# A change to a kernel

A Trainium2 kernel in raw Bass. Each change is traced through the code before it is run; then its result is given, and at the end why.

## The inputs

From the reference program:

~~~python
kernel_name = 'mk_adaln_ffn_d4_seqx_r8_621cd3'
~~~

The reference program's inputs, by name, type and shape:

~~~text
x: float32 [4, 256, 256]
fside_BxSxS_0: float32 [4, 256, 256]
cond_512: float32 [4, 64]
L0_cond_w: float32 [256]
L0_cond_u: float32 [256]
L0_ffn_gate_weight: float32 [128, 256]
L0_ffn_gate_up_proj: float32 [48, 192, 256]
L0_ffn_down_proj: float32 [48, 256, 96]
L0_ffn_old_to_new: int32 [128]
L1_cond_w: float32 [256]
L1_cond_u: float32 [256]
L1_ffn_router_w: float32 [8, 256]
L1_ffn_wg: float32 [8, 256, 176]
L1_ffn_wu: float32 [8, 256, 176]
L1_ffn_wd: float32 [8, 176, 256]
L1_ffn_sg: float32 [256, 352]
L1_ffn_su: float32 [256, 352]
L1_ffn_sd: float32 [352, 256]
L2_cond_w: float32 [256]
L2_cond_u: float32 [256]
L2_ffn_gate_w: float32 [14, 256]
L2_ffn_cls_w: float32 [14, 256]
L2_ffn_extra_scale: float32 [14]
L2_ffn_extra_bias: float32 [14]
L2_ffn_wg: float32 [14, 176, 256]
L2_ffn_wu: float32 [14, 176, 256]
L2_ffn_wd: float32 [14, 256, 176]
L2_ffn_sg: float32 [352, 256]
L2_ffn_su: float32 [352, 256]
L2_ffn_sd: float32 [256, 352]
L3_cond_w: float32 [256]
L3_cond_u: float32 [256]
L3_ffn_gate_weight: float32 [16, 256]
L3_ffn_fc_up_blocks_scale: float32 [16, 16, 128]
L3_ffn_fc_up_global_scale: float32 [1]
L3_ffn_fc_down_blocks_scale: float32 [16, 8, 256]
L3_ffn_fc_down_global_scale: float32 [1]
L3_ffn_fc_up_qweights: int32 [16, 256, 128]
L3_ffn_fc_down_qweights: int32 [16, 128, 256]
~~~

## The kernel

This version passes the check below. Parts that the changes do not touch are left out, as marked.

~~~python
from contextlib import ExitStack
import concourse.bass as bass
from concourse import mybir
P = 128
NB, NT, C = 4, 256, 256
TOK = NB * NT
KT = C // P
HALF = TOK // 2
TT = TOK // P
TH = TT // 2
NL = 4
TD = 64
UNITS = KT * NB
E0, KEPT, CAP, I0 = 128, 48, 96, 96
E1, I1, SH1 = 8, 176, 352
E2, I2, SH2 = 14, 176, 352
# ... lines 17 to 19 left out
CH = [CH0, -(-(E1 * I1 + SH1) // P), (E2 * I2 + SH2) // P]
EG, AG, BG = 4, 32, 3
assert EG * AG == P and AG * BG == CAP and EG * I0 == BG * P
NGR = KEPT // EG
# ... lines 24 to 27 left out
NE = [0, E1, E2, E3]
# ... lines 29 to 31 left out
KG = [0, 2 * (E1 + 1), 2 * (E2 + 1), 2 * E3]
# ... lines 33 to 35 left out
GW = [E0, E1, 2 * E2, E3]
# ... lines 37 to 41 left out
RC = E2 * I2
RBASE = [0, RC - E1 * I1, 0]
EARLY = RBASE[1] // P
Q0 = [0, UNITS + NGR, UNITS + NGR + 5]
QN = [0, 5, 7]
SHQ = [0]
for _l, _n in ((1, E1 * I1), (2, E2 * I2)):
    SHQ.append(SHQ[-1] + (_n + SH1 - 1) // P - _n // P + 1 + len(SHW))
assert Q0[2] + QN[2] == NL * UNITS and 4 * QN[1] <= BK[1] and 4 * QN[2] <= BK[2]
MAGIC = 12582912.0
assert I1 == I2 and SH1 == SH2 and TT * max(GW[1:]) <= 224
F32, F32R, BF16, I32 = mybir.dt.float32, mybir.dt.float32r, mybir.dt.bfloat16, mybir.dt.int32
U16 = mybir.dt.uint16
ALU = mybir.AluOpType
ACT = mybir.ActivationFunctionType
AX = mybir.AxisListType.X
def wait(eng, sem, value):
    if not isinstance(value, int) or value > 0:
        eng.wait_ge(sem, value)
def unpacked(layer, b):
    e = 2 * (b // 4) + b % 4 + 2 * QN[1] * (layer - 1)
    return e if layer < 3 and b % 4 < 2 and b < 4 * QN[layer] and e < E3 else None
def build(nc, xT, fT, cond, wu, o2n_row, o2n_col, gwT, rconst, gscale, wglu, wq, s_up, s_down, sel3,
          ident, tri, iota, out):
    with ExitStack() as ctx:
        def sb(name, shape, dt=F32):
            return ctx.enter_context(nc.sbuf_tensor(name, shape, dt))
        def sem(name):
            return ctx.enter_context(nc.semaphore(name))
        x = sb("x", [P, KT, TOK])
        cnd = sb("cnd", [P, KT, TOK])
        R = sb("R", [P, NL * UNITS, NT])
        fs = sb("fs", [P, UNITS, NT])
        ek = sb("ek", [P, UNITS, NT])
        ekv = sb("ekv", [P, UNITS, NT])
        fwd = sb("fwd", [P, 2, 2, NT])
        bwd = sb("bwd", [P, 2, 2, NT])
        dif = sb("dif", [P, 2, 2, NT])
        te = sb("te", [P, NB, TD])
        tfs = sb("tfs", [P, NB])
        tf = sb("tf", [P, NB])
        tdec = sb("tdec", [P, NB])
        wus = sb("wus", [P, NL, 2, KT])
        wexp = sb("wexp", [P, NL, KT])
        decay = sb("decay", [P, NL * UNITS])
        oscale = sb("oscale", [P, NL * UNITS])
        gws = sb("gws", [P, KT, sum(GW)])
        v8 = sb("v8", [P, TT, 8])
        r8 = sb("r8", [P, 4, TT])
        iota_s = sb("iota_s", [P, E0])
        iota16 = sb("iota16", [P, P], BF16)
        tri16 = sb("tri16", [P, P], BF16)
# ... lines 94 to 99 stand in the diff
        wsd = sb("wsd", [P, len(SHW), C])
        rcs = sb("rcs", [P, 2, E2])
        gsc = sb("gsc", [P, 2])
        ident_s = sb("ident_s", [P, P])
        minus_s = sb("minus_s", [P, P])
        with ExitStack() as layer0:
            def sb0(name, shape, dt=F32):
                return layer0.enter_context(nc.sbuf_tensor(name, shape, dt))
            wup = sb0("wup", [P, 2, 2 * KT, BG * P])
            wdn = sb0("wdn", [I0, 2, EG, C])
            xg = sb0("xg", [P, XG, C])
            xT_g = sb0("xT_g", [P, 2, KT, EG, CAP])
            a0 = sb0("a0", [I0, 2, 2, CAP])
            hT = sb0("hT", [I0, 2, EG, CAP])
            iota_tok = sb0("iota_tok", [P, TOK])
            L = sb0("L", [P, NCH, NV])
            seen = sb0("seen", [P, NCH])
            tokf = sb0("tokf", [P, NCH])
            idx = sb0("idx", [P, NCH], I32)
            gate0 = sb0("gate0", [P, NCH])
            with ExitStack() as routing:
                def sbr(name, shape, dt=F32):
                    return routing.enter_context(nc.sbuf_tensor(name, shape, dt))
                ctok = sbr("ctok", [P, TT, C])
                tri_s = sbr("tri_s", [P, P])
                o2n_ci = sbr("o2n_ci", [P, 1], I32)
                o2n_c = sbr("o2n_c", [P, 1])
                remap = sbr("remap", [P, KEPT])
                remap16 = sbr("remap16", [P, KEPT], BF16)
                miss = sbr("miss", [P, KEPT])
                gwn = sbr("gwn", [P, C])
                gwp = sbr("gwp", [P, KT, KEPT])
                row = sbr("row", [P, P])
                mask4 = sbr("mask4", [P, EG])
                lg0 = sbr("lg0", [P, TT, KEPT])
                mk0 = sbr("mk0", [P, TT, KEPT])
                ex0 = sbr("ex0", [P, TT, KEPT])
                sel16 = sbr("sel16", [P, TT, KEPT], BF16)
                blk_f = sbr("blk_f", [P, TT, KEPT])
                blk16 = sbr("blk16", [P, TT, KEPT], BF16)
                off16 = sbr("off16", [P, TT, KEPT], BF16)
# ... lines 141 to 155 left out
        with ExitStack() as tables:
# ... lines 157 to 162 left out
            lg = sbt("lg", [P, TT, 3 * E3])
# ... lines 164 to 196 left out
        r_ps = ctx.enter_context(nc.psum_tensor("r_ps", [P, 512], F32))
# ... lines 198 to 204 left out
        logits_ready, lgt, rexp, chosen2, pos2_done = (sem("logits_ready"), sem("lgt"), sem("rexp"),
# ... lines 206 to 220 left out
        y_in, fin_done, wkv_done = [sem("y_in0"), sem("y_in1")], sem("fin_done"), sem("wkv_done")
# ... lines 222 to 226 left out
        dif_ready, scan_ready, num_ready, R_ready = (sem("dif_ready"), sem("scan_ready"),
# ... lines 228 to 250 left out
        def batches(tensor, hf):
            return tensor[:, 0:UNITS, :].rearrange("p (k b) n -> p k (b n)", k=KT
# ... lines 253 to 256 left out
        def unit(tensor, q):
            return tensor[:, bass.ds(q, 1), :].rearrange("p a n -> p (a n)")
        def unit_back(tensor, q):
            return unit(tensor, q)[:, ::-1]
        @block.sync
        def _(sp):
            def load_group(g):
                s = g % 2
                wait(sp, u0_done, 2 * (g - 1))
# ... lines 266 to 269 left out
                wait(sp, d0_done, BG * (g - 1))
# ... lines 271 to 273 left out
            sp.dma_start(batches(fs, 0), fT.rearrange("k p n -> p k n")[:, :, 0:HALF]).then_inc(in_fs[0], 16)
# ... lines 275 to 277 left out
            for dst, src in ((o2n_ci[:, :], o2n_col),
                             (rcs[:, :, :].rearrange("p a n -> p (a n)"),
                              rconst.to_broadcast([P, 2 * E2])),
# ... lines 281 to 283 left out
            sp.dma_start(batches(fs, 1), fT.rearrange("k p n -> p k n")[:, :, HALF:TOK]
# ... lines 285 to 306 left out
            def load_shared(layer):
                first = NE[layer] * I1
                wait(sp, shd_done, NSH * (layer - 1))
# ... lines 310 to 328 left out
            def load_block(layer, b):
                n = B0[layer] + b
                w = n % WB
                wait(sp, bd_done, n - WB + 1)
# ... lines 333 to 343 left out
            def load_q(e):
                s = e % 2
                wait(sp, w3o_ready, e - 1)
# ... lines 347 to 400 left out
        def _(pe):
# ... lines 402 to 424 left out
            def wkv_sums(o):
                q, buf = UNIT0[o], o % 2
                bank = y_ps[:, buf, 1, :]
# ... lines 428 to 430 left out
                wait(pe, R_ready, 3 * (o - 1))
                pe.wait_ge(eukv_ready, o + 1)
                add(num, ident_s, dif[:, buf, 0, :], True, False)
                add(den, ident_s, unit(R, q), False, False)
                pe.wait_ge(scan_ready, o + 1)
                add(num, minus_s, unit(ekv, q), False, False)
                add(den, minus_s, unit(ek, q), False, False)
                add(bank, ident_s, fwd[:, buf, :, :].rearrange("p f n -> p (f n)"), False, False)
                add(bank, ident_s, bwd[:, buf, :, :].rearrange("p f n -> p (f n)"), False, True
# ... lines 440 to 450 left out
            def turn_c(layer, hf):
                wait(pe, ctok_ready, 4 * layer + 2 * hf)
# ... lines 453 to 480 left out
            def turn_x(g, b):
                j = g * BG + b
                pe.wait_ge(xg_in[j % XG], 16 * (j // XG + 1))
                wait(pe, xT_ready, j)
# ... lines 485 to 488 left out
            def up0(g, pair):
# ... lines 490 to 493 left out
                wait(pe, hT_ready, 2 * g + pair)
# ... lines 495 to 503 left out
            def down0(g):
# ... lines 505 to 507 left out
                for b in range(BG):
                    if b == 0:
                        wait(pe, o_lo_ready, BG * g - 1)
                    if b == 2:
                        wait(pe, o_lo_ready, BG * g)
# ... lines 513 to 553 left out
            def shared_gate(layer, k):
# ... lines 555 to 561 left out
                wait(pe, sha_ready, gk_)
# ... lines 563 to 566 left out
            def shared_up(layer, k):
                j, hf = k // 2, k % 2
                gk_, m, tok = NSH * (layer - 1) + k, SHW[k // 2], slice(hf * HALF, (hf + 1) * HALF)
                wait(pe, shh_ready, gk_)
# ... lines 571 to 584 left out
            def block_turn(layer, b):
                n = B0[layer] + b
                pe.wait_ge(xs_in[n % XB], 16 * (n // XB + 1))
                wait(pe, xs_ready, n)
                wait(pe, bht_ready, min(n - 2, B0[layer] + BK[layer]) if b >= 2 else B0[layer])
# ... lines 590 to 593 left out
            def block_up(layer, b, e):
# ... lines 595 to 597 left out
                wait(pe, bh_ready, n - 1)
# ... lines 599 to 615 left out
            def turn_h(layer, b):
# ... lines 617 to 619 left out
                wait(pe, bht_ready, n)
# ... lines 621 to 627 left out
            def block_down(layer, b, e):
# ... lines 629 to 631 left out
                wait(pe, o_ready, n)
# ... lines 633 to 721 left out
                    if b + 2 < BK[layer]:
                        block_turn(layer, b + 2)
                    if b + 1 < BK[layer]:
                        block_up(layer, b + 1, after)
                    turn_h(layer, b)
                    if b:
                        block_down(layer, b - 1, before)
                block_down(layer, BK[layer] - 1, this)
                if shared:
                    for k in range(SHEAD, NSH):
                        shared_gate(layer, k)
                        shared_up(layer, k)
                        if k > SHEAD:
                            shared_down(layer, k - 1)
                    shared_down(layer, NSH - 1)
                for hf in range(2):
                    final(layer, hf)
        @block.scalar
        def _(act):
            def sigmoid_x(layer, hf):
                for m in range(KT):
                    if layer:
                        act.wait_ge(x_ready, 4 * (layer - 1) + 2 * hf + m + 1)
                    elif hf == m == 0:
                        act.wait_ge(in_x, 16)
                    act.activation(blk(cnd, hf, m), blk(x, hf, m), ACT.Sigmoid).then_inc(sig_ready, 1)
            def route_exp(hf):
                act.wait_ge(shifted, hf + 1)
                act.activation(ex0[:, of_half(hf), :], lg0[:, of_half(hf), :], ACT.Exp).then_inc(exp0_ready, 1)
            def route_rows(hf):
                act.wait_ge(chosen0, hf + 1)
                act.activation(V[:, hf, 0, :, :], sel16[:, of_half(hf), :], ACT.Copy, scale=row1[:, 0:1])
                for i in range(TH):
                    ins = act.activation(V[:, hf, 1, i, :], sel16[:, hf * TH + i, :], ACT.Copy,
                                         scale=float(P * (hf * TH + i)))
                ins.then_inc(V_ready, 1)
            def store_c(layer, hf):
                for n in range(TH // 2):
                    act.wait_ge(ctok_turned, 4 * layer + 2 * hf + n + 1)
                    i = hf * TH + 2 * n
# ... lines 762 to 771 stand in the diff
                act.activation(ex[:, :, 0:n], lg[:, :, 0:n], ACT.Exp).then_inc(rexp, 1)
            def shared_silu(layer, k):
                n, m = NSH * (layer - 1) + k, SHW[k // 2]
                act.wait_ge(shg_done, n + 1)
                wait(act, shh_ready, n - 1)
                act.activation(act_sh[0:m, k % 2, :], u_ps[0:m, :], ACT.Silu).then_inc(sha_ready, 1)
            def bank2(n):
                return u_ps if n % 2 == 0 else g_ps[:, 0, :]
            def block_move(layer, b):
                n = B0[layer] + b
                act.wait_ge(xs_turned, n + 1)
                wait(act, bu_done, n - 1)
                act.activation(xT_s[:, n % 2, :, :].rearrange("p k n -> p (k n)"), r_ps[:, 0:KT * P], ACT.Copy
                               ).then_inc(xs_ready, 1)
            def block_act(layer, b):
                n = B0[layer] + b
                act.wait_ge(bu_done, n + 1)
                wait(act, bh_ready, n - 1)
                m, f = (I1, ACT.Silu) if layer < 3 else (I3, ACT.Relu)
                act.activation(a_s[:, n % 2, 0:m], bank2(n)[:, 0:m], f).then_inc(ba_ready, 1)
            def move_h(layer, b):
                n = B0[layer] + b
                act.wait_ge(bt_done, n + 1)
                wait(act, bd_done, n - 1)
                m, k = (IH, 2) if layer < 3 else (P, 1)
                act.activation(hT_s[0:m, n % 2, 0:k, :].rearrange("p h n -> p (h n)"),
                               r_ps[0:m, KT * P:(KT + k) * P], ACT.Copy).then_inc(bht_ready, 1)
            def block_out(layer, b):
                n = B0[layer] + b
                act.wait_ge(bd_done, n + 1)
                wait(act, y_out[n % OB], 16 * (n // OB))
                act.activation(o_s[:, n % OB, :], g_ps[:, 1, n % 2 * C:(n % 2 + 1) * C], ACT.Copy
                               ).then_inc(o_ready, 1)
            def gate_diagonals(layer, i):
                if i == 0:
                    act.wait_ge(gk_ready, layer)
                for j in range(2):
                    ins = act.activation(diag[:, j, i, :], ident_s[:, :], ACT.Copy, scale=gk[:, j, i:i + 1])
                if i == TT - 1:
                    ins.then_inc(diag_ready, 1)
            def scale_w3(e):
                act.wait_ge(deq_ready, e + 1)
                wait(act, w3_in[e % 2], 16 * (e // 2))
# ... lines 815 to 819 left out
            def exp_uk(layer):
                act.wait_ge(uk_more, layer)
                e = R[:, layer * UNITS:(layer + 1) * UNITS, :]
                act.activation(e, e, ACT.Exp).then_inc(euk_ready, 1)
            def move_x(g, b):
                j = g * BG + b
                act.wait_ge(xg_turned, j + 1)
                if b == 0:
                    wait(act, u0_done, 2 * (g - 1))
# ... lines 829 to 831 left out
            def silu0(g, pair):
                act.wait_ge(u0_done, 2 * g + pair + 1)
                wait(act, hT_ready, 2 * g + pair - 1)
                bank = u_ps[0:I0, 0:4 * CAP].rearrange("p (e q n) -> p e q n", e=2, q=2)
                act.activation(a0[:, pair, :, :], bank[:, :, 0, :], ACT.Silu).then_inc(a0_ready, 1)
            def out_hi(g, b):
                j = g * BG + b
                act.wait_ge(d0_done, j + 2 if b == 0 else j + 1)
                wait(act, comb_done, j - BG + 1)
                act.activation(o_hi[:, b, :], g_ps[:, b // 2, b % 2 * C:(b % 2 + 1) * C], ACT.Copy,
                               scale=gate0[:, j:j + 1]).then_inc(o_hi_ready, 1)
            act.wait_ge(in_wu, 16)
            act.activation(wexp[:, :, :], wus[:, :, 0, :], ACT.Exp).then_inc(act_done, 1)
            act.wait_ge(act_done, 1)
            act.activation(wexp[:, :, :], wexp[:, :, :], ACT.Exp, scale=-1.0).then_inc(wexp_ready, 1)
            act.wait_ge(tf_ready, 1)
            act.activation(tf[:, :], tfs[:, :], ACT.Exp, scale=-1.0).then_inc(tf_ready, 1)
            for hf in range(2):
                act.wait_ge(kmin_ready, hf + 1)
                act.activation(batches(ek, hf), batches(ek, hf), ACT.Exp).then_inc(ek_ready, 1)
                act.wait_ge(uk_ready, hf + 1)
                act.activation(batches(R, hf), batches(R, hf), ACT.Exp).then_inc(euk_ready, 1)
            for hf in range(2):
                sigmoid_x(0, hf)
            act.wait_ge(gwt_done, 1)
            act.activation(gwn[:, :], r_ps[:, 0:C], ACT.Copy).then_inc(gwn_ready, 1)
            act.wait_ge(gwp_done, 1)
            act.activation(gwp[:, :, :].rearrange("p k e -> p (k e)"), u_ps[:, 0:KT * KEPT], ACT.Copy
                           ).then_inc(gwp_ready, 1)
            for hf in range(2):
                store_c(0, hf)
                route_exp(hf)
                route_rows(hf)
            for layer in range(1, NL):
                exp_uk(layer)
            for b in range(BG):
                move_x(0, b)
            act.wait_ge(gate0_ready, 1)
            for g in range(NGR):
                for b in range(BG):
                    if g + 1 < NGR:
                        move_x(g + 1, b)
                    if b < 2:
                        silu0(g, b)
                for b in range(BG):
                    out_hi(g, b)
            for layer in range(1, NL):
                shared = layer < 3
# ... lines 880 to 889 stand in the diff
                if shared:
                    for k in range(SHEAD):
                        shared_silu(layer, k)
                block_move(layer, 0)
                block_move(layer, 1)
                block_act(layer, 0)
                for b in range(BK[layer]):
                    if b + 2 < BK[layer]:
                        block_move(layer, b + 2)
                    if b + 1 < BK[layer]:
                        block_act(layer, b + 1)
                    move_h(layer, b)
                    if b:
                        block_out(layer, b - 1)
                    if b < TT:
                        gate_diagonals(layer, b)
                    e = unpacked(layer, b)
                    if e is not None:
                        scale_w3(e)
                block_out(layer, BK[layer] - 1)
                if shared:
                    for k in range(SHEAD, NSH):
                        shared_silu(layer, k)
        @block.vector
        def _(dve):
            count = [0]
            def link(ins):
                count[0] += 1
                ins.then_inc(dve_done, 1)
                dve.wait_ge(dve_done, count[0])
            def scans(q, src_q, buf):
                dec = decay[:, bass.ds(q, 1)].to_broadcast([P, NT])
                for n, src in enumerate((ekv, ek)):
                    dve.tensor_tensor_scan(fwd[:, buf, n, :], dec, unit(src, src_q), 0.0, ALU.mult, ALU.add)
                    last = dve.tensor_tensor_scan(bwd[:, buf, n, ::-1], dec, unit_back(src, src_q), 0.0,
                                                  ALU.mult, ALU.add)
                last.then_inc(scan_ready, 1)
            def invert(o, buf, sums=None):
                dve.wait_ge(num_ready, o + 1)
                den = fwd[:, buf, 1, :]
# ... lines 930 to 933 left out
            def ratio(o, q, buf, sums=None):
                dve.wait_ge(R_ready, o * 3 + 2)
                dve.scalar_tensor_tensor(out=unit(R, q), in0=fwd[:, buf, 0, :] if sums is None else sums[:, 0:NT],
                                         scalar=oscale[:, bass.ds(q, 1)], in1=fwd[:, buf, 1, :],
# ... lines 938 to 942 left out
            dve.tensor_scalar(batches(ek, 0), batches(fs, 0), 30.0, None, ALU.min).then_inc(kmin_ready, 1)
            dve.wait_ge(in_wu, 16)
            def add_u0(hf):
                for kt in range(KT):
                    units = half_units(hf, kt)
                    ins = dve.tensor_scalar(R[:, units, :], fs[:, units, :], wus[:, 0, 1, kt:kt + 1], 30.0,
                                            ALU.add, ALU.min)
                ins.then_inc(uk_ready, 1)
            def weigh(hf):
                dve.wait_ge(ek_ready, hf + 1)
                link(dve.tensor_tensor(batches(ekv, hf), batches(ek, hf), batches(fs, hf), ALU.mult))
            add_u0(0)
            dve.wait_ge(tf_ready, 2)
            link(dve.tensor_scalar(tf[:, :], tf[:, :], 1.0, None, ALU.add))
            link(dve.reciprocal(tf[:, :], tf[:, :]))
            link(dve.tensor_scalar(tdec[:, :], tf[:, :], 0.5, 0.5, ALU.mult, ALU.add))
# ... lines 959 to 964 left out
            link(dve.tensor_scalar(oscale[:, :].rearrange("p (a b) -> p a b", b=NB),
                                   tf[:, :].unsqueeze(1).to_broadcast(shape), 0.2, 0.8,
# ... lines 967 to 974 left out
            def router0_tables():
# ... lines 976 to 984 left out
                dve.tensor_reduce(row1[:, :], row[:, :], AX, ALU.add)
                link(dve.tensor_scalar(remap[:, :], iota_s[:, 0:KEPT], o2n_c[:, 0:1], None, ALU.is_equal))
                dve.tensor_copy(remap16[:, :], remap[:, :]).then_inc(tables_ready, 1)
                link(dve.tensor_scalar(row1[:, :], row1[:, :], 1.0, None, ALU.add))
                dve.tensor_scalar(spare[:, :], iota_s[:, 0:BK[3]], float(P), float(2 * TOK), ALU.mult, ALU.add)
                for j in range(2):
                    cols = slice(j * TT, (j + 1) * TT)
                    dve.tensor_scalar(code[:, 0, cols], row1[:, 0:1].to_broadcast([P, TT]), 2.0, j - 1.0,
# ... lines 993 to 995 left out
                link(dve.tensor_scalar(spare[:, :], spare[:, :], row1[:, 0:1], None, ALU.add))
# ... lines 997 to 1001 left out
            for o in range(UNITS // 2 - 1):
# ... lines 1003 to 1005 left out
                if o == 0:
                    dve.wait_ge(in_fs[1], 16)
                    dve.tensor_scalar(batches(ek, 1), batches(fs, 1), 30.0, None, ALU.min
# ... lines 1009 to 1011 left out
            finish0(UNITS // 2 - 1)
            def cond(layer, hf):
                for m in range(KT):
                    dve.wait_ge(sig_ready, 4 * layer + 2 * hf + m + 1)
                    q = layer * UNITS + m * NB + hf * NB // 2
                    dve.tensor_tensor(blk(cnd, hf, m), blk(cnd, hf, m),
                                      R[:, q:q + NB // 2, :].rearrange("p a n -> p (a n)"), ALU.mult
# ... lines 1019 to 1029 left out
            def softmax_parts(layer, src, n):
                link(dve.tensor_reduce(r8[:, 0, :], src, AX, ALU.max))
                dve.tensor_tensor(lg[:, :, 0:n], src, spread(r8[:, 0, :], n), ALU.subtract
                                  ).then_inc(lgt, 1)
                dve.wait_ge(rexp, [0, 1, 3, 4][layer])
# ... lines 1035 to 1037 left out
            def choose(src, n):
                order = iota_s[:, 0:n].unsqueeze(1).to_broadcast([P, TT, n])
                for j in range(2):
# ... lines 1041 to 1047 left out
                    if j == 0:
                        left = lg[:, :, 0:n]
# ... lines 1050 to 1075 left out
            def slots(layer):
# ... lines 1077 to 1082 left out
                link(dve.tensor_tensor(nb[:, 1, 0:n], incl[:, 0:n], nb[:, 0, 0:n], ALU.subtract))
                at = lg[:, :, 0:n]
# ... lines 1085 to 1106 left out
                link(dve.tensor_tensor(less[:, 0:k, 0:n], incl[:, 0:n].unsqueeze(1).to_broadcast([P, k, n]),
                                       iota_s[:, 0:k].unsqueeze(2).to_broadcast([P, k, n]), ALU.is_le))
                link(dve.tensor_reduce(bef[:, 0:k], less[:, 0:k, 0:n], AX, ALU.add))
                dve.tensor_scalar(be[:, 0:k], bef[:, 0:k], float(n - 1), None, ALU.min).then_inc(be_ready, 1)
            def read_lists2(layer):
                k = BK[layer]
                o = 224 + (TT + 1) * E3
                dve.wait_ge(lists2_done, layer)
                link(dve.tensor_reduce(took[:, 0:k], r_ps[:, o:o + 2 * k].rearrange("p (v k) -> p k v", v=2), AX, ALU.add))
                link(dve.tensor_scalar(half_t[:, 0:k], took[:, 0:k], 0.5, -0.75, ALU.mult, ALU.add))
                link(dve.tensor_scalar(half_t[:, 0:k], half_t[:, 0:k], MAGIC, None, ALU.add))
                dve.tensor_scalar(idx_g[:, 0:k], half_t[:, 0:k], -MAGIC, 0.0, ALU.add, ALU.max).then_inc(idxg_ready, 1)
                link(dve.tensor_scalar(empty[:, 0:k], took[:, 0:k], 0.5, None, ALU.is_lt))
                link(dve.tensor_tensor(empty[:, 0:k], empty[:, 0:k], spare[:, 0:k], ALU.mult))
                link(dve.tensor_tensor(took[:, 0:k], took[:, 0:k], empty[:, 0:k], ALU.add))
                dve.tensor_scalar(idx_s[:, 0:k], took[:, 0:k], -1.0, None, ALU.add).then_inc(idx2_ready, 1)
            def shared_product(layer, k):
                n, m = NSH * (layer - 1) + k, SHW[k // 2]
                dve.wait_ge(sha_ready, n + 1)
                dve.wait_ge(shu_done, n + 1)
                wait(dve, shd_done, n - 1)
                dve.tensor_tensor(h_sh[0:m, k % 2, :], act_sh[0:m, k % 2, :], g_ps[0:m, 0, :], ALU.mult
                                  ).then_inc(shh_ready, 1)
            def block_hidden(layer, b):
                n = B0[layer] + b
                wait(dve, bt_done, n - 1)
                bank = u_ps if n % 2 == 0 else g_ps[:, 0, :]
                dve.wait_ge(ba_ready, n + 1)
                if layer < 3:
                    dve.tensor_tensor(h_s[:, n % 2, :], a_s[:, n % 2, :], bank[:, I1:2 * I1], ALU.mult
                                      ).then_inc(bh_ready, 1)
                else:
                    a = a_s[:, n % 2, 0:P]
                    dve.tensor_tensor(h_s[:, n % 2, 0:P], a, a, ALU.mult).then_inc(bh_ready, 1)
            def unpack(e):
                s = e % 2
                dve.wait_ge(q_in[s], 16 * (2 + KT) * (e // 2 + 1))
                dve.scalar_tensor_tensor(out=raw_s[:, s, :], in0=raw_q[:, s, :], scalar=-8.0, in1=raw_s[:, s, :],
                                         op0=ALU.add, op1=ALU.mult).then_inc(deq_ready, 1)
            def wkv_part(q, ph):
                buf, dec = q % 2, decay[:, q:q + 1].to_broadcast([P, NT])
# ... lines 1148 to 1160 stand in the diff
                    link(dve.reciprocal(den, den))
                    dve.scalar_tensor_tensor(out=unit(R, q), in0=num, scalar=oscale[:, q:q + 1], in1=den,
                                             op0=ALU.mult, op1=ALU.mult).then_inc(wkv_done, 1)
                    dve.wait_ge(wkv_done, q - Q0[1] + 1)
            def magnitude(dst, src):
                return dve.scalar_tensor_tensor(out=dst, in0=src, scalar=-1.0, in1=src, op0=ALU.mult,
                                                op1=ALU.max)
            def route_choose(hf):
                half = of_half(hf)
                dve.wait_ge(logits0_done, hf + 1)
                link(dve.tensor_tensor(lg0[:, half, :], y_ps[:, 0, hf, 0:TH * KEPT].rearrange("p (i e) -> p i e", e=KEPT),
                                       miss[:, :].unsqueeze(1).to_broadcast([P, TH, KEPT]), ALU.add))
                for i in range(TT)[half]:
                    ins = dve.max(v8[:, i, :], lg0[:, i, :])
                link(ins)
                for i in range(TT)[half]:
                    ins = dve.match_replace(mk0[:, i, :], v8[:, i, :], lg0[:, i, :], MARK)
                link(ins)
                dve.tensor_scalar(sel16[:, half, :], mk0[:, half, :], MARK, None, ALU.is_equal).then_inc(chosen0, 1)
                dve.tensor_tensor(lg0[:, half, :], lg0[:, half, :],
                                  v8[:, half, 0:1].to_broadcast([P, TH, KEPT]), ALU.subtract).then_inc(shifted, 1)
            def route_gates(hf):
                half = of_half(hf)
                dve.wait_ge(exp0_ready, hf + 1)
                e, left = ex0[:, half, :], lg0[:, half, :]
                link(dve.scalar_tensor_tensor(out=e, in0=mk0[:, half, :], scalar=MARK, in1=e,
                                              op0=ALU.is_equal, op1=ALU.mult))
                link(dve.tensor_reduce(r8[:, 2, half], e, AX, ALU.add))
                link(dve.reciprocal(r8[:, 3, half], r8[:, 2, half]))
                link(dve.tensor_tensor(e, e, r8[:, 3, half].unsqueeze(2).to_broadcast([P, TH, KEPT]), ALU.mult))
                link(dve.tensor_copy(V[:, hf, 2, :, :], e))
                link(dve.tensor_tensor(left, e, V[:, hf, 2, :, :], ALU.subtract))
                link(dve.tensor_copy(V[:, hf, 3, :, :], left))
                link(dve.tensor_tensor(V[:, hf, 4, :, :], left, V[:, hf, 3, :, :], ALU.subtract))
            def route_slots(hf):
                half = of_half(hf)
                dve.wait_ge(pos_done, hf + 1)
                p = y_ps[:, 1, hf, 0:TH * KEPT].rearrange("p (i e) -> p i e", e=KEPT)
                b = blk_f[:, half, :]
                link(dve.tensor_scalar(b, p, AG - 0.5, None, ALU.is_gt))
                link(dve.scalar_tensor_tensor(out=b, in0=p, scalar=2 * AG - 0.5, in1=b, op0=ALU.is_gt, op1=ALU.add))
# ... lines 1202 to 1205 left out
                wait(dve, lists_done, hf)
# ... lines 1207 to 1217 left out
                ins.then_inc(AB_ready, 1)
            def read_lists():
                n = NCH * NV // 2
                dve.wait_ge(lists_done, 2)
                mask = mask4[:, :].unsqueeze(1).to_broadcast([P, n, EG])
                for k, bank in enumerate((u_ps, r_ps)):
                    ins = dve.tensor_tensor(M[:, k * n:(k + 1) * n, :],
                                            bank[:, 0:n * EG].rearrange("p (k e) -> p k e", e=EG), mask, ALU.mult)
                link(ins)
                link(dve.tensor_reduce(L[:, :, :].rearrange("p j v -> p (j v)"), M[:, :, :], AX, ALU.add))
                link(dve.tensor_tensor(seen[:, :], L[:, :, 0], L[:, :, 1], ALU.add))
                dve.tensor_scalar(tokf[:, :], seen[:, :], -1.0, None, ALU.add)
                dve.tensor_scalar(idx[:, :], seen[:, :], -1.0, 0.0, ALU.add, ALU.max).then_inc(idx_ready, 1)
                link(dve.tensor_tensor(gate0[:, :], L[:, :, 3], L[:, :, 4], ALU.add))
                dve.tensor_tensor(gate0[:, :], gate0[:, :], L[:, :, 2], ALU.add).then_inc(gate0_ready, 1)
                dve.wait_ge(gate0_ready, 1)
            def place_tokens(g, b):
                j = g * BG + b
                wait(dve, comb_done, j - BG + 1)
                dve.tensor_scalar(P1[:, b, :], iota_tok[:, :], tokf[:, j:j + 1], None, ALU.is_equal
                                  ).then_inc(P1_ready, 1)
            def hidden0(g, pair):
                dve.wait_ge(a0_ready, 2 * g + pair + 1)
                wait(dve, d0_done, BG * (g - 1))
                bank = u_ps[0:I0, 0:4 * CAP].rearrange("p (e q n) -> p e q n", e=2, q=2)
                dve.tensor_tensor(hT[:, g % 2, 2 * pair:2 * pair + 2, :], a0[:, pair, :, :], bank[:, :, 1, :],
                                  ALU.mult).then_inc(hT_ready, 1)
            def out_lo(g, b):
                j = g * BG + b
                dve.wait_ge(o_hi_ready, j + 2 if b == 0 else j + 1)
                dve.scalar_tensor_tensor(out=o_lo[:, b, :], in0=g_ps[:, b // 2, b % 2 * C:(b % 2 + 1) * C],
                                         scalar=gate0[:, j:j + 1], in1=o_hi[:, b, :].bitcast(F32),
                                         op0=ALU.mult, op1=ALU.subtract).then_inc(o_lo_ready, 1)
            def router(layer):
                n = NE[layer]
                rp = r_ps[:, 0:TT * GW[layer]].rearrange("p (i e) -> p i e", i=TT)
                dve.wait_ge(logits_ready, layer)
                if layer == 1:
                    softmax_parts(1, rp, n)
                    choose(ex[:, :, 0:n], n)
# ... lines 1258 to 1263 stand in the diff
                    link(dve.reciprocal(r8[:, 3, :], r8[:, 1, :]))
                    link(dve.tensor_tensor(ex[:, :, 0:n], ex[:, :, 0:n], spread(r8[:, 3, :], n), ALU.mult))
                    link(dve.tensor_tensor(lg[:, :, E2:2 * E2], ex[:, :, 0:n],
                                           rcs[:, 1:2, :].to_broadcast([P, TT, n]), ALU.add))
                    choose(lg[:, :, E2:2 * E2], n)
                    link(dve.tensor_tensor(ex[:, :, 0:n], ex[:, :, 0:n],
                                           rcs[:, 0:1, :].to_broadcast([P, TT, n]), ALU.mult))
                    link(dve.tensor_scalar(ex[:, :, 0:n], ex[:, :, 0:n], 1.0, None, ALU.add))
                    gates_of(ex[:, :, 0:n], n, False)
                else:
                    a, b, z = (lg[:, :, j * n:(j + 1) * n] for j in range(3))
                    dve.tensor_scalar(a, rp, 0.0, None, ALU.min)
                    link(dve.tensor_copy(z, rp))
                    dve.scalar_tensor_tensor(out=b, in0=z, scalar=-1.0, in1=z, op0=ALU.mult, op1=ALU.min)
                    link(dve.tensor_reduce(r8[:, 0, :], a, AX, ALU.max))
                    dve.tensor_tensor(a, a, spread(r8[:, 0, :], n), ALU.subtract).then_inc(lgt, 1)
                    dve.wait_ge(rexp, 4)
                    link(dve.tensor_scalar(ex[:, :, n:2 * n], ex[:, :, n:2 * n], 1.0, None, ALU.add))
                    link(dve.reciprocal(ex[:, :, n:2 * n], ex[:, :, n:2 * n]))
                    link(dve.tensor_tensor(ex[:, :, 0:n], ex[:, :, 0:n], ex[:, :, n:2 * n], ALU.mult))
                    dve.tensor_reduce(r8[:, 1, :], ex[:, :, 0:n], AX, ALU.add)
                    choose(ex[:, :, 0:n], n)
                    gates_of(ex[:, :, 0:n], n, True)
            weigh(1)
            cond(0, 0)
            missing()
            scans0(4)
            route_choose(0)
            finish0(4)
            scans0(5)
            route_gates(0)
            finish0(5)
            scans0(6)
            route_slots(0)
            finish0(6)
            scans0(7)
            finish0(7)
            cond(0, 1)
            route_choose(1)
            route_gates(1)
# ... lines 1304 to 1306 left out
            for g in range(NGR):
                q = UNITS + g
                hidden0(g, 0)
                scans(q, q % UNITS, q % 2)
# ... lines 1311 to 1319 left out
            q = UNITS + NGR - 1
# ... lines 1321 to 1325 left out
            for layer in range(1, NL):
# ... lines 1327 to 1338 left out
                for b in range(BK[layer]):
                    block_hidden(layer, b)
                    if layer < 3 and b < 4 * QN[layer]:
                        wkv_part(Q0[layer] + b // 4, b % 4)
# ... lines 1343 to 1353 left out
        def _(pool):
            def wkv_dif(o, q, src_q, buf):
                e, dv, d = unit(R, q), dif[:, buf, 0, :], dif[:, buf, 1, :]
                pool.tensor_tensor(d, e, unit(ek, src_q), ALU.subtract).then_inc(dif_ready, 1)
                pool.wait_ge(dif_ready, (o - UNITS) * 2 + 1)
                pool.tensor_tensor(dv, d, unit(fs, src_q), ALU.mult).then_inc(dif_ready, 1)
            def wkv_sum(o, buf):
                pool.wait_ge(scan_ready, o + 1)
                pool.wait_ge(dif_ready, (o - UNITS) * 2 + 2)
                s = fwd[:, buf, :, :].rearrange("p f n -> p (f n)")
                pool.tensor_tensor(s, s, bwd[:, buf, :, :].rearrange("p f n -> p (f n)"), ALU.add
                                   ).then_inc(sum_ready, 1)
                pool.wait_ge(sum_ready, o - UNITS + 1)
                pool.tensor_tensor(s, s, dif[:, buf, :, :].rearrange("p f n -> p (f n)"), ALU.add
                                   ).then_inc(num_ready, 1)
            def euk_v(o):
                if o == UNITS // 2:
                    pool.wait_ge(euk_ready, 2)
                wait(pool, num_ready, o - 1)
                pool.tensor_tensor(dif[:, o % 2, 0, :], unit(R, UNIT0[o]), unit(fs, UNIT0[o]), ALU.mult
# ... lines 1374 to 1379 left out
            def add_u(layer):
                for kt in range(KT):
                    q = layer * UNITS + kt * NB
                    ins = pool.tensor_scalar(R[:, q:q + NB, :], fs[:, kt * NB:(kt + 1) * NB, :],
                                             wus[:, layer, 1, kt:kt + 1], 30.0, ALU.add, ALU.min)
                ins.then_inc(uk_more, 1)
            def gather(g, b):
                j = g * BG + b
                wait(pool, xg_turned, j - XG + 1)
# ... lines 1389 to 1392 left out
            for o in range(UNITS):
                euk_v(o)
                if o == 1:
                    tables()
                if o == 3:
                    pool.wait_ge(in_fs[1], 16)
                if o in (3, 5, 7):
                    add_u(o // 2)
            pool.wait_ge(idx_ready, 1)
            pool.wait_ge(ctab_in, 32)
            for g in range(2):
                for b in range(BG):
                    gather(g, b)
            for g in range(NGR):
                q = UNITS + g
                if q % UNITS == 0:
                    pool.wait_ge(euk_ready, 2 + q // UNITS)
                pool.wait_ge(num_ready, q - 1)
                wkv_dif(q, q, q % UNITS, q % 2)
                for b in range(BG):
                    if g + 2 < NGR:
                        gather(g + 2, b)
                    if b == 1:
                        wkv_sum(q, q % 2)
            def gather2(layer, b):
                n = B0[layer] + b
                wait(pool, xs_turned, n - XB + 1)
                pool.indirect_dma_start(out=xs[:, n % XB, :], out_offset=None, in_=ctab,
                                        in_offset=bass.IndirectOffsetOnAxis(ap=idx_g[:, b:b + 1], axis=0)
                                        ).then_inc(xs_in[n % XB], 16)
            def scatter2(layer, b):
                n = B0[layer] + b
                pool.wait_ge(o_ready, n + 1)
                pool.indirect_dma_start(out=ybuf, out_offset=bass.IndirectOffsetOnAxis(ap=idx_s[:, b:b + 1], axis=0),
                                        in_=o_s[:, n % OB, :], in_offset=None).then_inc(y_out[n % OB], 16)
            pool.wait_ge(euk_ready, 1 + NL)
            pool.wait_ge(num_ready, Q0[1])
            for layer in range(1, NL):
                pool.wait_ge(idxg_ready, layer)
                pool.wait_ge(ctab_in, 32 * (layer + 1))
                for b in range(XB):
                    gather2(layer, b)
# ... lines 1435 to 1444 stand in the diff
                        scatter2(layer, b - 1)
                scatter2(layer, BK[layer] - 1)
def constants():
    import numpy as np
    sels = []
    for n_exp, inter, shared, chunks in ((KEPT, I0, 0, CH[0]), (E1, I1, SH1, CH[1]), (E2, I2, SH2, CH[2])):
        rows = n_exp + (shared > 0)
        s = np.zeros((P, chunks * P), np.float32)
        for e in range(n_exp + (shared > 0)):
            cols = slice(e * inter, (e + 1) * inter) if e < n_exp else slice(e * inter, e * inter + shared)
            s[e, cols] = 1.0
            s[rows + e, cols] = 1.0
        sels.append(s.reshape(P, chunks, P).transpose(1, 0, 2))
    sel3 = np.zeros((E3, KG[3], P), np.float32)
    for e in range(E3):
        sel3[e, [e, E3 + e], :] = 1.0
    tri = np.triu(np.ones((P, P), np.float32), 1)
    iota = np.tile(np.arange(E0, dtype=np.float32), (P, 1))
    return sels, sel3, np.eye(P, dtype=np.float32), tri, iota
def pack_glu(gate, up, down, sel, chunks):
    import numpy as np
    pad = chunks * P - gate.shape[1]
    gate, up = (np.pad(a, ((0, 0), (0, pad))) for a in (gate, up))
    down = np.pad(down, ((0, pad), (0, 0)))
    gu = [a.reshape(KT, P, chunks, P).transpose(2, 1, 0, 3).reshape(chunks, P, KT * P) for a in (gate, up)]
    return np.concatenate(gu + [sel, down.reshape(chunks, P, C)], axis=2)
def kernel(**inputs):
    import numpy as np
    import concourse.bacc as bacc
    from concourse import mybir as _mybir
    from concourse.bass_utils import run_bass_kernel_spmd
    a = {k: np.asarray(v) for k, v in inputs.items()}
    sels, sel3, ident, tri, iota = constants()
    def rows(w):
        return w.reshape(-1, C).T
    def cols(w):
        return w.transpose(0, 2, 1).reshape(-1, C)
    gu = a["L0_ffn_gate_up_proj"]
    packs = [pack_glu(rows(gu[:, :I0]), rows(gu[:, I0:]), cols(a["L0_ffn_down_proj"]), sels[0], CH[0])]
    flat = {n: a["L1_ffn_" + n].transpose(1, 0, 2).reshape(C, -1) for n in ("wg", "wu")}
    packs.append(pack_glu(np.concatenate([flat["wg"], a["L1_ffn_sg"]], 1),
# ... lines 1486 to 1519 left out
~~~

## The check

Each version is built for the chip and then run in the instruction-level simulator with its race detector on. The run must end, and the outputs must be finite and agree with the reference within bounds. A version can fail by a data race, a semaphore race, a deadlock, NaN or inf, wrong values, a read of memory that it has not written, or a refusal by the build. The simulator fills memory that was never written with NaN and refuses most reads of bytes that still belong to an earlier tile.

## Change 1, to the kernel above

~~~diff
--- before.py
+++ after.py
@@ -94,6 +94,7 @@
         ones16 = sb("ones16", [P, P], BF16)
         ones_f = sb("ones_f", [P, E3])
         row1 = sb("row1", [P, 1])
+        scrap = sb("scrap", [P, 1])
         spare = sb("spare", [P, BK[3]])
         code = sb("code", [P, 2, 2 * TT], BF16)
         wsu = sb("wsu", [P, 2 * KT, SH1])
@@ -762,10 +763,12 @@
                     dst = (ctok2 if layer else ctok)[:, i:i + 2, :]
                     act.activation(dst, g_ps[:, n, :].rearrange("p (i c) -> p i c", c=C), ACT.Copy
                                    ).then_inc(ctok_ready, 1)
-            def scores_silu(layer):
+            def scores_sigmoid(layer):
                 act.wait_ge(logits_ready, layer)
                 scores = r_ps[:, 0:TT * 2 * E2].rearrange("p (i e) -> p i e", i=TT)
-                act.activation(lg[:, :, E2:2 * E2], scores[:, :, E2:2 * E2], ACT.Silu).then_inc(rexp, 1)
+                act.activation(lg[:, :, E2:2 * E2], scores[:, :, E2:2 * E2], ACT.Sigmoid).then_inc(rexp, 1)
+            def table_of(function):
+                act.activation(scrap[:, :], tf[:, 0:1], function)
             def router_exp(layer):
                 n = 2 * E3 if layer == 3 else NE[layer]
                 act.wait_ge(lgt, layer)
@@ -880,10 +883,12 @@
                 sigmoid_x(layer, 0)
                 sigmoid_x(layer, 1)
                 if layer == 2:
-                    scores_silu(layer)
+                    scores_sigmoid(layer)
+                    table_of(ACT.Exp)
                     store_c(layer, 0)
                     router_exp(layer)
                 else:
+                    table_of(ACT.Exp)
                     router_exp(layer)
                     store_c(layer, 0)
                 store_c(layer, 1)
@@ -1148,13 +1153,17 @@
                 num, den = fwd[:, buf, 0, :], fwd[:, buf, 1, :]
                 both = fwd[:, buf, :, :].rearrange("p f n -> p (f n)")
                 if ph < 2:
+                    dv, d = dif[:, buf, 0, :], dif[:, buf, 1, :]
+                    if ph == 0:
+                        link(dve.tensor_tensor(d, unit(R, q), unit(ek, q % UNITS), ALU.subtract))
+                    else:
+                        dve.tensor_tensor(dv, d, unit(fs, q % UNITS), ALU.mult)
                     src = (ekv, ek)[ph]
                     dve.tensor_tensor_scan(fwd[:, buf, ph, :], dec, unit(src, q % UNITS), 0.0, ALU.mult, ALU.add)
                     link(dve.tensor_tensor_scan(bwd[:, buf, ph, ::-1], dec, unit_back(src, q % UNITS), 0.0,
                                                 ALU.mult, ALU.add))
                 elif ph == 2:
                     link(dve.tensor_tensor(both, both, bwd[:, buf, :, :].rearrange("p f n -> p (f n)"), ALU.add))
-                    dve.wait_ge(dif_ready, (q - UNITS) * 2 + 2)
                     link(dve.tensor_tensor(both, both, dif[:, buf, :, :].rearrange("p f n -> p (f n)"), ALU.add))
                     link(dve.tensor_scalar(den, den, 1e-8, None, ALU.max))
                 else:
@@ -1258,6 +1267,7 @@
                     gates_of(ex[:, :, 0:n], n, True)
                 elif layer == 2:
                     dve.wait_ge(rexp, 2)
+                    link(dve.tensor_tensor(lg[:, :, E2:2 * E2], rp[:, :, n:2 * n], lg[:, :, E2:2 * E2], ALU.mult))
                     link(dve.tensor_tensor(lg[:, :, 0:n], rp[:, :, 0:n], lg[:, :, E2:2 * E2], ALU.mult))
                     link(magnitude(lg[:, :, 0:n], lg[:, :, 0:n]))
                     softmax_parts(2, lg[:, :, 0:n], n)
@@ -1435,10 +1445,6 @@
                 for b in range(BK[layer]):
                     if b and b + XB - 1 < BK[layer]:
                         gather2(layer, b + XB - 1)
-                    if layer < 3 and b < 4 * QN[layer] and b % 4 == 0:
-                        q = Q0[layer] + b // 4
-                        wait(pool, wkv_done, q - Q0[1] - 1)
-                        wkv_dif(q, q, q % UNITS, q % 2)
                     if b == 0:
                         pool.wait_ge(idx2_ready, layer)
                     else:
~~~

### Trace

1. Hunks in order.
 - Allocation: new persistent SBUF tensor `scrap`, [P, 1] F32.
 - Scalar functions: `scores_silu` becomes `scores_sigmoid`, with the same source `r_ps`, the same destination `lg[:, :, E2:2*E2]` and the same `rexp` increment. New `table_of` reads `tf[:, 0:1]` and writes `scrap`, with no semaphore.
 - Scalar layer loop: layer 2 runs sigmoid, `table_of(ACT.Exp)`, `store_c`, `router_exp`; layers 1 and 3 run `table_of` before `router_exp`.
 - `wkv_part`: phase 0 now computes `d` on Vector with a link, phase 1 computes `dv` with no link, and phase 2 loses its `dif_ready` wait.
 - `router(2)`: one added linked multiply, `rp[:, :, n:2n]` by `lg[:, :, E2:2*E2]`, in place.
 - GpSimd loop: the `wkv_dif` block and its `wkv_done` wait are removed.

2. `scrap` costs 4 bytes per partition, apart from any padding. The total cannot be formed because many allocations are left out, so no space claim follows. Nothing reads `scrap`, and its first access is a write.

3. `table_of` reads `tf[:, 0:1]`. Who wrote it, and is that ordered before Scalar reads it? Scalar writes `tf` with Exp and increments `tf_ready`. Vector waits `tf_ready` 2, then writes `tf` through `link(dve.tensor_scalar(tf...1.0...))` and `link(dve.reciprocal(tf...))`. `table_of` first runs in layer 1, after Scalar has passed `act.wait_ge(shifted, hf + 1)` and `act.wait_ge(chosen0, hf + 1)`. Those increments come from Vector instructions issued after the linked `tf` writes, so the read is ordered. Lines 959 to 964 and 967 to 974 are left out, but they too come before `route_choose` on Vector. The values are a reciprocal of 1 + exp, so they lie in (0, 1] and their Exp is finite.

4. The three `table_of` calls write the same `scrap`. Is that an unordered write pair? All are on the Scalar queue, which the Trainium skill's PSUM page calls strict FIFO. Between the calls there is also a semaphore chain: `router_exp(1)` follows `table_of` and increments `rexp`, Vector waits `rexp` 1 in `softmax_parts`, and Scalar later waits on block results derived from that. The write pair is ordered.

5. Layer 2 scores. With n = E2 = 14 and GW[2] = 28, `rp` is `r_ps[:, 0:224]` viewed as [P, 8, 28]. `rp[:, :, 14:28]` is exactly the slice Scalar took as `scores[:, :, E2:2 * E2]`. The product x·sigmoid(x) equals the former Silu result. Shapes are [P, 8, 14] on all three operands. One input is in PSUM and one in SBUF, so the limit of one PSUM tensor input on Vector holds. The output overwrites its own input elementwise with an identical pattern.

6. Does the new read of `r_ps` collide with Scalar's read of the same bank? `dve.wait_ge(rexp, 2)` stands directly above. The increments are 1 from `router_exp(1)`, 2 from `scores_sigmoid`, 3 from `router_exp(2)` and 4 from layer 3. Value 2 therefore means the sigmoid has completed, since 3 needs `lgt` 2, which Vector issues later. Scalar's next work is `table_of` on SBUF and `store_c` on `g_ps`. Could TensorE write that bank meanwhile? Its lines there are left out. The following printed multiply still reads `rp` after the new one, so the last `rp` read stays in the same place and any release signal still follows it.

7. The new multiply is linked, so the second multiply sees its result. `softmax_parts(2, ...)` then waits `rexp` 3. No `rexp` count has shifted, because `table_of` increments nothing.

8. `wkv_part` geometry: UNITS = 8, NGR = 12, Q0 = [0, 20, 25], QN = [0, 5, 7]. First trip: layer 1, b = 0, q = 20, buf 0, phase 0, `ek` unit 4. Middle: layer 2, b = 4, q = 26, buf 0, unit 2. Last: layer 2, b = 24 to 27, q = 31, buf 1, unit 7. `d` = R(q) − ek and `dv` = d·fs match the operands of `wkv_dif`, with `dv` in slot 0 (numerator) and `d` in slot 1 (denominator). All operands are [P, 256] F32 starting at partition 0, so two SBUF inputs in different quadrants do not occur.

9. GpSimd used to hold `euk_ready` 5 before reading R. Vector has no printed wait on it. Can Vector read R(24..31) before `exp_uk(3)`? GpSimd still executes `pool.wait_ge(euk_ready, 1 + NL)`, value 5 (2 from the halves, 3 from `exp_uk`), before the first `gather2`. The gather raises `xs_in`, TensorE's `block_turn` waits on it, Scalar's `block_move` waits on `xs_turned`, and then `block_act` raises `ba_ready`. Vector's `block_hidden(1, 0)` runs `dve.wait_ge(ba_ready, n + 1)` immediately before `wkv_part(20, 0)`. That chain orders the read after all three Exp passes.

10. Can Vector overwrite `dif` while GpSimd still reads it for q = 18 or 19? `pool.wait_ge(num_ready, Q0[1])` requires 20, which is the sums of all q below 20, before that same `gather2`. The chain of step 9 therefore covers buffers 0 and 1. TensorE's reads of `dif` for units 0 to 7 feed earlier `num_ready` counts and are covered too.

11. Reuse of `dif` inside the new code: q = 22 phase 0 rewrites buffer 0, whose last reader is phase 2 of q = 20, a linked add on Vector. This replaces the removed `wkv_done` wait.

12. `d` is linked in phase 0 before `dv` reads it in phase 1. `dv` itself is unlinked. Is it stale when phase 2 reads it? The two phase 1 scans follow, and the second is linked. The engine is strict FIFO, and the Vector page says one intervening operation or a semaphore removes the stale read; here there are both, plus the linked first add of phase 2. The unlinked forward scan is read in phase 2 under the same cover. The removed `dif_ready` wait has no other producer to guard against.

13. Removed waits on GpSimd: `wkv_done` and the internal `dif_ready`. The gathers keep `xs_turned` and the scatters keep `o_ready`, so buffers `xs` and `o_s` do not rest on `wkv_done`. `dif_ready` now stops at 24; the printed waits on it run only for q = 8 to 19 and top out at 24. `wkv_done` is still raised and awaited by Vector itself, 12 times. No cycle arises, as edges across engines were only dropped.

14. Weighing: no fault was found on the printed lines. The riskiest new access is Vector's read of R(q) and write of `dif` in phase 0. It is closed by `pool.wait_ge(euk_ready, 1 + NL)` and `pool.wait_ge(num_ready, Q0[1])`, carried to Vector by `dve.wait_ge(ba_ready, n + 1)`. Remaining doubt lies in left-out lines and in small rounding differences at expert selection. The forecast is a pass.

Verdict before the run: it passes the check (chance of passing: 91 in 100).

### Result

The version passed the check.

## Why change 1 passed

A near version produced NaN or inf:

~~~text
NonfiniteError: dt.float32@row1_set:[[1, 128], [1, 1]]_acted has 40 nonfinite elements, 31.25%
~~~

From that version to this one:

~~~diff
--- before.py
+++ after.py
@@ -769,5 +769,5 @@
                 act.activation(lg[:, :, E2:2 * E2], scores[:, :, E2:2 * E2], ACT.Sigmoid).then_inc(rexp, 1)
             def table_of(function):
-                act.activation(scrap[:, :], row1[:, :], function)
+                act.activation(scrap[:, :], tf[:, 0:1], function)
             def router_exp(layer):
                 n = 2 * E3 if layer == 3 else NE[layer]
@@ -1154,4 +1154,9 @@
                 both = fwd[:, buf, :, :].rearrange("p f n -> p (f n)")
                 if ph < 2:
+                    dv, d = dif[:, buf, 0, :], dif[:, buf, 1, :]
+                    if ph == 0:
+                        link(dve.tensor_tensor(d, unit(R, q), unit(ek, q % UNITS), ALU.subtract))
+                    else:
+                        dve.tensor_tensor(dv, d, unit(fs, q % UNITS), ALU.mult)
                     src = (ekv, ek)[ph]
                     dve.tensor_tensor_scan(fwd[:, buf, ph, :], dec, unit(src, q % UNITS), 0.0, ALU.mult, ALU.add)
@@ -1160,5 +1165,4 @@
                 elif ph == 2:
                     link(dve.tensor_tensor(both, both, bwd[:, buf, :, :].rearrange("p f n -> p (f n)"), ALU.add))
-                    dve.wait_ge(dif_ready, (q - UNITS) * 2 + 2)
                     link(dve.tensor_tensor(both, both, dif[:, buf, :, :].rearrange("p f n -> p (f n)"), ALU.add))
                     link(dve.tensor_scalar(den, den, 1e-8, None, ALU.max))
@@ -1442,8 +1446,4 @@
                     if b and b + XB - 1 < BK[layer]:
                         gather2(layer, b + XB - 1)
-                    if layer < 3 and b < 4 * QN[layer] and b % 4 == 0:
-                        q = Q0[layer] + b // 4
-                        wait(pool, wkv_done, q - Q0[1] - 1)
-                        wkv_dif(q, q, q % UNITS, q % 2)
                     if b == 0:
                         pool.wait_ge(idx2_ready, layer)
~~~

The easiest place to break was a value, not an ordering: `table_of(ACT.Exp)` computes a result that no printed line reads, yet the check refuses a non-finite result of that activation. The line that keeps it right is `act.activation(scrap[:, :], tf[:, 0:1], function)`.

`tf` is written with Exp of scale -1.0. Vector then adds 1.0 and applies `link(dve.reciprocal(tf[:, :], tf[:, :]))`. The value is at most 1, so its Exp is at most about 2.72. Vector issues those linked writes before the instructions that raise `shifted` and `chosen0`, which Scalar awaits before layer 1, so the read is ordered.

The near version read `row1[:, :]` instead, and its message names `row1_set` with 40 nonfinite elements, 31.25% of 128. The reduction that fills `row1` takes its input from left-out lines. The later `+ 1.0` and the count fit a value of partition index plus one, 1 to 128. The natural logarithm of the largest fp32 value is about 88.7, so Exp overflows for 89 to 128: exactly 40 values.

The deciding rule comes from the stated check and the message: a non-finite result of an activation fails even when it is unused. The overflow itself is fp32 arithmetic.

The trace in hindsight. The forecast was right. Step 3 decided it: it bounded `tf` in (0, 1], found its Exp finite, and ordered the read. Step 14 called the `dif` access the riskiest. The near version did not contain that access, so its run says nothing about it; what broke there was the operand of the Exp.



Step 3 rested on left-out lines 959 to 964 and 967 to 974 not rewriting `tf`. Steps 2 and 6 also met left-out lines, for the space sum and TensorE's use of the `r_ps` bank. The pass settles space and, in the simulator, the ordering of `dif` and rounding at expert selection. Chip behaviour was not run.

To carry over. When a dummy activation is added whose result is unused, bound the function over the values its operand really holds, because this check rejects an overflow even in an activation's output that nothing reads.
